# AdaLN transformer block with causal attention and top-2 mixture of experts

A Trainium2 kernel in Tile, and a series of changes to it. Each change is traced through the code, then its result is given.

The kernel first makes the modulation rows. It then runs causal attention over four batches of sixteen heads, in groups of four, and last a mixture of experts with shared experts. The query, key, value and output projections form seven products per 2x2 split through `seven`, with temporaries in single-slot tags and results in three `w` banks of PSUM. Python generators cut this work into pieces, and `weave` places pieces of a fill between the steps of the score and value work. In the attention part the order of PE and SP is fixed as the code issues it, while the other engines may be reordered. Tile slots and semaphores are assigned from the recorded reads and writes, so a read is ordered only behind writes issued before it.

## The inputs

The reference program's inputs, by name, type and shape:

~~~text
L0_attn_x: float32 [4, 512, 512]
L0_attn_Wq: float32 [512, 2048]
L0_attn_bq: float32 [2048]
L0_attn_Wk: float32 [512, 2048]
L0_attn_bk: float32 [2048]
L0_attn_Wv: float32 [512, 2048]
L0_attn_bv: float32 [2048]
L0_attn_Wo: float32 [2048, 512]
L0_attn_bo: float32 [512]
L0_ffn_gate_weight: float32 [8, 512]
L0_ffn_w_gate: float32 [8, 352, 512]
L0_ffn_w_up: float32 [8, 352, 512]
L0_ffn_w_down: float32 [8, 512, 352]
L0_ffn_sw_gate: float32 [704, 512]
L0_ffn_sw_up: float32 [704, 512]
L0_ffn_sw_down: float32 [512, 704]
L0_c: float32 [4, 512]
L0_wmod: float32 [512, 3072]
~~~

## The kernel

This version passes the check below. Parts that the changes do not touch are left out, as marked.

~~~python
from contextlib import ExitStack
import concourse.bass as bass
import concourse.tile as tile
from concourse import mybir
from concourse._compat import with_exitstack
from concourse.masks import make_causal_mask, make_identity
F32 = mybir.dt.float32
AF = mybir.ActivationFunctionType
ALU = mybir.AluOpType
AX = mybir.AxisListType
PSUM = bass.MemoryType.PSUM
P = 128
B, S, D = 4, 512, 512
H, DH = 16, 128
NE, F, NSH = 8, 352, 2
NC = D // P
NTB = S // P
GH = 4
NG = H // GH
HW = S // 2
QT = S // H
FCH = [(0, 128), (128, 128), (256, 96)]
FS = NSH * F
SCH = [(i * P, min(P, FS - i * P)) for i in range(-(-FS // P))]
EW = 2 * NC * F + len(FCH) * D
SW = 2 * NC * FS + len(SCH) * D
EGU = 2 * NC * F
TOPK = 2
CAP = B * S
NT = TOPK * B * S // P + NE - 1
NFILL = 15
NROW = NE * CAP + (NE - 1) * P
I32 = mybir.dt.int32
MASKED = -3.0e38
EPS = 1e-5
SA, CA, GA, SB, CB, GB = range(6)
# ... lines 37 to 55 left out
):
    nc = tc.nc
    qscale = DH**-0.5
    ENG = mybir.EngineType
    const = ctx.enter_context(tc.tile_pool(name="const", bufs=1))
    psum = ctx.enter_context(tc.tile_pool(name="psum", bufs=2, space=PSUM))
    small = ctx.enter_context(tc.tile_pool(name="small", bufs=4))
    work = ctx.enter_context(tc.tile_pool(name="work", bufs=2))
    banks = ExitStack()
    attention = True
    psum2 = banks.enter_context(tc.tile_pool(name="psum2", bufs=1, space=PSUM))
    def bank(tag, name):
        if tag in ("ps", "pt"):
            return psum.tile([P, 512], F32, tag=tag, name=name)
        bufs = {"w": 3, "po": 1}.get(tag) if attention else 2
        return psum2.tile([P, 512], F32, tag=tag, bufs=bufs, name=name)
    ident = const.tile([P, P], F32, name="ident")
    make_identity(nc, ident)
    cmask = const.tile([P, P], F32, name="cmask")
    make_causal_mask(nc, cmask, mask_val=MASKED)
    ones = const.tile([P, P], F32, name="ones")
    nc.gpsimd.memset(ones, 1.0)
    before = const.tile([P, P], F32, name="before")
# ... lines 79 to 87 left out
    rank = const.tile([P, NE], F32, name="rank")
    slot0 = const.tile([P, NE], F32, name="slot0")
    full = const.tile([P, B * NTB], F32, name="full")
    ltri = const.tile([P, NE, NE], F32, name="ltri")
    tileno = const.tile([P, NT], F32, name="tileno")
# ... lines 93 to 101 left out
    nothing = const.tile([P, P], F32, name="nothing")
    nc.gpsimd.memset(nothing, 0.0)
    dram = ctx.enter_context(tc.tile_pool(name="dram", bufs=1, space=bass.MemoryType.DRAM))
    xs = dram.tile([NROW, D], F32, name="xs")
    ys = dram.tile([NT * P, D], F32, name="ys")
    cT = const.tile([P, NC, B], F32, name="cT")
    nc.sync.dma_start(out=cT, in_=cond)
    bqT = const.tile([P, H], F32, name="bqT")
    bkT = const.tile([P, H], F32, name="bkT")
    bvT = const.tile([P, H], F32, name="bvT")
    gwT = const.tile([P, NC, NE], F32, name="gwT")
    mod = const.tile([P, 2, NC, B], F32, name="mod")
    hots = [const.tile([P, B * NTB, NE], F32, name=f"hots_{k}") for k in range(TOPK)]
    cw = [const.tile([P, B * NTB], F32, name=f"cw_{k}") for k in range(TOPK)]
    slots = [const.tile([P, B * NTB], I32, name=f"slots_{k}") for k in range(TOPK)]
    at = const.tile([P, B * NTB, NE], F32, name="at")
    seen = const.tile([P, B * NTB + 1, NE], F32, name="seen")
    nc.gpsimd.memset(seen[:, 0, :], 0.0)
    xr = dram.tile([B - 1, P, NTB * D], F32, name="xr")
    h2 = dram.tile([B, P, NC * S], F32, name="h2")
    xres = {}
    mod_rows = dram.tile([6, B, D], F32, name="mod_rows")
    cs = small.tile([P, NC, B], F32, tag="cs", bufs=1, name="cs")
    nc.scalar.activation(cs, cT, AF.Silu)
    def load_wmod(pool, tag, sec):
        wm = pool.tile([P, NC, D], F32, tag=tag, bufs=2 if tag == "kT" else 1, name=f"wm_{sec}")
        nc.sync.dma_start(
            out=wm,
            in_=wmod[:, sec * D : (sec + 1) * D].rearrange("(c p) n -> p c n", p=P),
        )
        return wm
    def modulate(sec, wm):
        pm = bank("ps", f"pm_{sec}")[:B, :]
        for c in range(NC):
            nc.tensor.matmul(
                pm, lhsT=cs[:, c, :], rhs=wm[:, c, :], start=(c == 0), stop=(c == NC - 1)
            )
        row = work.tile([B, D], F32, tag="gy", name=f"row_{sec}")
        if sec in (CA, CB):
            nc.vector.tensor_scalar_add(row, pm, 1.0)
        elif sec in (SA, SB):
            nc.vector.tensor_copy(row, pm)
        else:
            sgn = work.tile([B, D], F32, tag="gy", name=f"sgn_{sec}")
            nc.vector.tensor_scalar(sgn, pm, 0.0, 2.0, op0=ALU.is_ge, op1=ALU.mult)
            nc.vector.tensor_scalar_mul(row, pm, -1.0)
            nc.vector.tensor_max(row, row, pm)
            nc.vector.tensor_scalar_max(row, row, 0.25)
            nc.vector.tensor_scalar_add(sgn, sgn, -1.0)
            nc.vector.tensor_mul(row, row, sgn)
        if sec in (SA, CA):
            pt = bank("pt", f"pmt_{sec}")
            for c in range(NC):
                nc.tensor.transpose(
                    pt[:, c * B : (c + 1) * B], row[:, c * P : (c + 1) * P], ident[:B, :B]
                )
            nc.vector.tensor_copy(
                mod[:, sec].rearrange("p c b -> p (c b)"), pt[:, : NC * B]
            )
        else:
            nc.sync.dma_start(out=mod_rows[sec], in_=row)
    def spread(dst, sec, b=None):
        if b is None:
            src = mod_rows[sec].unsqueeze(0).to_broadcast([P, B, D])
        else:
            src = mod_rows[sec, b : b + 1, :].to_broadcast([P, D])
        nc.sync.dma_start(out=dst, in_=src)
    right = ExitStack()
    left = ExitStack()
    h2s = {}
    def normed(b, n):
        if n == 1:
            src = xh = late["first"]
        else:
            src = xres[b]
            xh = work.tile([P, NTB, D], F32, tag="xh", bufs=1, name=f"xh_{n}_{b}")
            rows = late["mod"]
        mv = small.tile([P, NTB, 2], F32, tag="mv", name=f"mv_{n}_{b}")
        for t in range(NTB):
            st = small.tile([P, 6], F32, tag="st", name=f"st_{n}_{b}_{t}")
            nc.vector.bn_stats(st, src[:, t, :])
            nc.vector.bn_aggr(mv[:, t, :], st)
            if t == 1:
                yield
        rstd = small.tile([P, NTB], F32, tag="rstd", name=f"rstd_{n}_{b}")
        nc.vector.tensor_scalar_add(rstd, mv[:, :, 1], EPS)
        nc.vector.reciprocal(rstd, rstd)
        nc.scalar.activation(rstd, rstd, AF.Sqrt)
        yield
        for t in range(NTB):
            nc.vector.tensor_scalar(
                xh[:, t, :],
                src[:, t, :],
                mv[:, t, 0:1],
                rstd[:, t : t + 1],
                op0=ALU.subtract,
                op1=ALU.mult,
            )
            if n == 2:
                nc.vector.tensor_mul(xh[:, t, :], xh[:, t, :], rows[0])
                nc.gpsimd.tensor_add(xh[:, t, :], xh[:, t, :], rows[1])
            if t == 1:
                yield
        late[b] = xh
    def load_rows_of(b):
        late["mod"] = [
            work.tile([P, D], F32, tag=f"rows{k}", bufs=1, name=f"rows{k}_{b}")
            for k in range(2)
        ]
        spread(late["mod"][0], CB, b)
        spread(late["mod"][1], SB, b)
    def turned_block(b, n, xh, c):
        pt = bank("pt", f"pln_{n}_{b}_{c}")
        for t in range(NTB):
            nc.tensor.transpose(
                pt[:, t * P : (t + 1) * P], xh[:, t, c * P : (c + 1) * P], ident
            )
        return pt
    def turn(b, c, xh, dst):
        pt = turned_block(b, 1, xh, c)
        kh, c2 = divmod(c, 2)
        dst = dst[:, 2 * kh : 2 * kh + 2, c2, :]
        pt = pt.rearrange("p (s w) -> p s w", s=2)
        scale, shift = mod[:, CA, c, b : b + 1], mod[:, SA, c, b : b + 1]
        if c2 == 0:
            nc.scalar.activation(dst, pt, AF.Identity, bias=shift, scale=scale)
        else:
            nc.vector.tensor_scalar(
                dst, pt, scale, shift, op0=ALU.mult, op1=ALU.add
            )
    def bc(a):
        return a.unsqueeze(2).to_broadcast([P, NTB, NE])
    def route(b, xh):
        def t8(tag):
            return small.tile([P, NTB, NE], F32, tag=tag, bufs=2, name=f"{tag}_{b}")
        def t1(tag):
            return small.tile([P, NTB], F32, tag=tag, bufs=2, name=f"{tag}_{b}")
        sc, red = t8("sc"), t1("red")
        hTs = {}
        def logits(c):
            pl = bank("w" if attention else "po", f"prt_{b}_{c}")[:, : NTB * NE]
            for t in range(NTB):
                nc.tensor.matmul(
# ... lines 245 to 251 left out
            if c == 0:
                nc.vector.tensor_copy(sc, pl)
            else:
                nc.vector.tensor_add(sc, sc, pl)
        for c in range(NC):
            pt = turned_block(b, 2, xh, c)
            if b + 1 < B:
                hTs[c] = work.tile([P, S], F32, tag="gy", name=f"hT_{b}_{c}")
            else:
                hTs[c] = h2s[b][:, c, :]
            nc.scalar.copy(hTs[c], pt)
            if b + 1 < B:
                nc.sync.dma_start(out=h2[b, :, c * S : (c + 1) * S], in_=hTs[c])
            if c > 0:
                logits(c - 1)
# ... lines 267 to 276 left out
        def top(k):
            best, first = t1(f"m{k}"), t1(f"f{k}")
            hot = hots[k][:, blks, :]
            nc.vector.tensor_reduce(best, sc, AX.X, ALU.max)
            nc.vector.tensor_tensor(hot, sc, bc(best), ALU.is_equal)
            nc.vector.tensor_tensor(
                hot, hot, rank.unsqueeze(1).to_broadcast([P, NTB, NE]), ALU.mult
            )
            nc.vector.tensor_reduce(first, hot, AX.X, ALU.max)
            nc.vector.tensor_tensor(hot, hot, bc(first), ALU.is_equal)
            return best, hot
        m1, hot1 = top(0)
        yield
        nc.vector.scalar_tensor_tensor(
            sc, hot1, -2.0, sc, op0=ALU.mult, op1=ALU.add
        )
        m2, hot2 = top(1)
        den = t1("den")
        nc.vector.tensor_add(den, m1, m2)
# ... lines 296 to 299 left out
        yield
        hit = t8("hit")
        nc.vector.tensor_add(hit, hot1, hot2)
        for t in range(NTB):
            k = b * NTB + t
            nc.vector.tensor_add(seen[:, k + 1, :], seen[:, k, :], hit[:, t, :])
        yield
        pr = bank("pt", f"prk_{b}")[:, : NTB * NE]
        nc.tensor.matmul(
            pr, lhsT=before, rhs=hit.rearrange("p t e -> p (t e)"), start=True, stop=False
        )
        nc.tensor.matmul(
            pr,
# ... lines 313 to 317 left out
        nc.vector.tensor_tensor(
            at[:, blks, :],
            pr.rearrange("p (t e) -> p t e", e=NE),
            slot0.unsqueeze(1).to_broadcast([P, NTB, NE]),
            ALU.add,
        )
# ... lines 324 to 341 left out
    def plan_tiles(shp):
        def t(tag, *dims, dt=F32):
            return shp.tile([P, *dims], dt, tag=tag, name=tag)
        def over(a, n):
            return a.unsqueeze(1).to_broadcast([P, n, a.shape[1]])
        def each(a, n):
            return a.unsqueeze(2).to_broadcast([P, a.shape[1], n])
        pn = bank("pt", "pn")[:, :NE]
        nc.tensor.matmul(pn, lhsT=ones, rhs=seen[:, B * NTB, :], start=True, stop=True)
        count = t("count", NE)
        nc.vector.tensor_copy(count, pn)
        begun = t("begun", NE, B * NTB)
        nc.vector.tensor_tensor(
            begun, each(count, B * NTB), over(full, NE), ALU.is_gt
        )
        tiles = t("tiles", NE)
        nc.vector.tensor_reduce(tiles, begun, AX.X, ALU.add)
        upto = t("upto", NE, NE)
        nc.vector.tensor_tensor(upto, ltri, over(tiles, NE), ALU.mult)
        ends = t("ends", NE)
        nc.vector.tensor_reduce(ends, upto, AX.X, ALU.add)
        past = t("past", NT, NE)
        nc.vector.tensor_tensor(past, each(tileno, NE), over(ends, NT), ALU.is_ge)
        which = t("which", NT)
        nc.vector.tensor_reduce(which, past, AX.X, ALU.add)
        nc.vector.tensor_scalar_min(which, which, float(NE - 1))
        expert_of = t("expert_of", NT, dt=I32)
        nc.vector.tensor_copy(expert_of, which)
        step = t("step", NE)
        nc.vector.tensor_scalar(
            step, tiles, float(-P), float(CAP), op0=ALU.mult, op1=ALU.add
        )
        nc.vector.tensor_tensor(past, past, over(step, NT), ALU.mult)
        nc.vector.tensor_reduce(which, past, AX.X, ALU.add)
        nc.vector.scalar_tensor_tensor(
            which, tileno, float(P), which, op0=ALU.mult, op1=ALU.add
        )
        row_of = t("row_of", NT, dt=I32)
        nc.vector.tensor_copy(row_of, which)
        move = t("move", NE)
        nc.vector.tensor_sub(move, ends, tiles)
        nc.vector.scalar_tensor_tensor(
            move, move, float(P), slot0, op0=ALU.mult, op1=ALU.subtract
        )
        nc.vector.tensor_add(at, at, over(move, B * NTB))
        rows = []
        for k in range(TOPK):
            mine, row, found = t("mine", B * NTB, NE), t("row", B * NTB), t(f"rows{k}", B * NTB, dt=I32)
            nc.vector.tensor_mul(mine, hots[k], at)
            nc.vector.tensor_reduce(row, mine, AX.X, ALU.add)
            nc.vector.tensor_copy(found, row)
            rows.append(found)
        return expert_of, row_of, rows
    PROD = [(0, 0), (1, 2), (6, 3), (3, 6), (4, 1), (5, 5), (2, 4)]
    def sums_of_a(eng, w):
        eng.tensor_add(w[:, 4], w[:, 2], w[:, 3])
        eng.tensor_sub(w[:, 2], w[:, 0], w[:, 2])
        eng.tensor_sub(w[:, 5], w[:, 4], w[:, 0])
        eng.tensor_sub(w[:, 6], w[:, 1], w[:, 5])
    def sums_of_b(eng, w):
        eng.tensor_sub(w[:, 4], w[:, 3], w[:, 1])
        eng.tensor_sub(w[:, 1], w[:, 1], w[:, 0])
        eng.tensor_sub(w[:, 5], w[:, 3], w[:, 1])
        eng.tensor_sub(w[:, 6], w[:, 5], w[:, 2])
    att = left.enter_context(tc.tile_pool(name="att", bufs=2))
    wts = right.enter_context(tc.tile_pool(name="wts", bufs=2, side="right"))
    def seven(name, n, mm, take):
        def product(k):
            w = bank("w", f"w{k}_{name}")[:, :n]
            mm(k - 1, w)
            return w
        def tmp(k):
            return att.tile(
                [P, n], F32, tag=f"{k}_{n}", bufs=1, name=f"{k}_{name}"
            )
        p1, u2, u3 = (tmp(k) for k in ("p1", "u2", "u3"))
        p5 = tmp("p5") if "p5" in take else None
        take["p1"](p1, product(1))
        yield
        take["11"](product(2), p1)
        yield
        take["u2"](u2, product(6), p1)
        yield
        take["u3"](u3, product(7), u2)
        yield
        w5 = product(5)
        if "p5" in take:
            take["p5"](p5, w5)
        take["22"](p5 if "p5" in take else w5, u3)
        u4 = None
        if "u4" in take:
            u4 = tmp("p1")
            take["u4"](u4, p5 if "p5" in take else w5, u2)
        yield
        take["21"](product(4), u3)
        yield
        take["12"](product(3), *((p5, u2) if u4 is None else (u4,)))
    sbk = const.tile([P, H], F32, name="sbk")
    dbk = const.tile([P, H // 2], F32, name="dbk")
    dbq = const.tile([P, H // 2], F32, name="dbq")
    def load_wq(j):
        w = wts.tile([P, 7, 2, DH], F32, tag="wq", name="wq")
        nc.sync.dma_start(out=w[:, :4].rearrange("p q c n -> p (q c n)"), in_=wq[j])
        sums_of_a(nc.gpsimd, w)
        return w
    def load_wk(i):
        w = wts.tile([P, 7, 2, DH], F32, tag="wk", name="wk")
        nc.sync.dma_start(out=w[:, :4].rearrange("p q c n -> p (q c n)"), in_=wk[i])
        sums_of_a(nc.gpsimd, w)
        return w
    def load_wv(g):
        w = wts.tile([P, 7, 2, 2 * DH], F32, tag="wv", bufs=1, name="wv")
        nc.sync.dma_start(out=w[:, :4].rearrange("p q c n -> p (q c n)"), in_=wv[g])
        sums_of_a(nc.gpsimd, w)
        return w
    def load_wo(b, g):
        w = att.tile([P, 2, 7, HW], F32, tag="wo", bufs=1, name=f"wo_{b}_{g}")
        nc.sync.dma_start(
            out=w[:, :, :4, :].rearrange("p h q n -> p h (q n)"),
            in_=wo[g].rearrange("p (h q) -> p h q", h=2),
        )
        nc.gpsimd.tensor_mul(
            w[:, :, :4, :].rearrange("p h (k s) n -> p h k (s n)", k=2),
            w[:, :, :4, :].rearrange("p h (k s) n -> p h k (s n)", k=2),
            ga_bc[b].unsqueeze(1).unsqueeze(1).to_broadcast([P, 2, 2, D]),
        )
        sums_of_b(nc.gpsimd, w.rearrange("p h q n -> p q h n"))
        return w
    def project_q(b, j, w, qT):
        def mm(i, dst):
            sa, sb_ = PROD[i]
            for c in range(2):
                nc.tensor.matmul(
                    dst,
                    lhsT=w[:, sa, c, :],
                    rhs=h7[b][:, sb_, c, :],
                    start=c == 0,
                    stop=c == 1,
                )
        tokens = qT.rearrange("p (t j) -> p t j", j=H)
        def out(r, s):
            return tokens[:, s * HW : (s + 1) * HW, j + r * (H // 2)]
        bias, d = bqT[:, j : j + 1], dbq[:, j : j + 1]
        yield from seven(
            f"q_{b}_{j}",
            HW,
            mm,
            {
                "p1": lambda o, p: nc.scalar.activation(o, p, AF.Identity, bias=bias),
                "u2": lambda o, p, u: nc.vector.tensor_add(o, p, u),
                "u3": lambda o, p, u: nc.vector.scalar_tensor_tensor(
                    o, p, d, u, op0=ALU.add, op1=ALU.add
                ),
                "22": lambda p, u3: nc.vector.tensor_add(out(1, 1), p, u3),
                "u4": lambda o, p, u2: nc.vector.tensor_add(o, p, u2),
                "21": lambda p, u3: nc.vector.tensor_sub(out(1, 0), u3, p),
                "11": lambda p, p1: nc.vector.tensor_add(out(0, 0), p, p1),
                "12": lambda p, u4: nc.vector.tensor_add(out(0, 1), p, u4),
            },
        )
    def project_k(b, g, ws2, kT):
        def mm(k, dst):
            sa, sb_ = PROD[k]
            for q in range(2):
                for c in range(2):
                    nc.tensor.matmul(
                        dst[:, q * HW : (q + 1) * HW],
                        lhsT=ws2[q][:, sa, c, :],
                        rhs=h7[b][:, sb_, c, :],
                        start=q == 0 and c == 0,
                        stop=q == 1 and c == 1,
                    )
        def out(r, s):
            return kT[:, :, r, s * HW : (s + 1) * HW]
        def by_pair(a):
            return a.rearrange("p (q n) -> p q n", q=2)
        def biased(o, p, biases, scale):
            for q in range(2):
                nc.scalar.activation(
                    o[:, q], p[:, q], AF.Identity, bias=biases[q], scale=scale
                )
        def add(o, p, u, scale=qscale):
            nc.vector.scalar_tensor_tensor(
                o, by_pair(p), scale, by_pair(u), op0=ALU.mult, op1=ALU.add
            )
# ... lines 527 to 529 left out
        def u3(o, p, u):
            biased(by_pair(o), by_pair(p), d, qscale)
            nc.gpsimd.tensor_add(o, o, u)
# ... lines 533 to 550 left out
    def halves(a):
        return a.rearrange("p (t n) -> p t n", t=2)
# ... lines 553 to 564 left out
        def out(r, s):
            return v[:, 2 * s : 2 * s + 2, r * HW : (r + 1) * HW]
# ... lines 567 to 584 left out
    def project_out(b, g, oSs, w):
# ... lines 586 to 596 left out
        def into(r, s):
            return xres[b][:, 2 * r : 2 * r + 2, s * HW : (s + 1) * HW]
        def add(eng, r, s, *terms):
            for t in terms:
                eng.tensor_add(into(r, s), into(r, s), halves(t))
        def last(p, p5, u2):
            add(nc.vector, 0, 1, p)
            add(nc.gpsimd, 0, 1, p5, u2)
        def less(p, u3):
            nc.vector.tensor_sub(into(1, 0), into(1, 0), halves(p))
            add(nc.gpsimd, 1, 0, u3)
        def first(p, p1):
            add(nc.vector, 0, 0, p)
            add(nc.gpsimd, 0, 0, p1)
# ... lines 611 to 625 left out
    QO = [i * (i + 1) // 2 * P for i in range(NTB)]
    KO = [0, 512, 896, 1152]
    def scores(name, u, h, qT, kT, prob):
        rsum = small.tile([P, NTB], F32, tag="rsum", name=f"rsum_{name}")
        for i in range(NTB):
# ... lines 631 to 641 left out
            nmax = small.tile([P, 1], F32, tag="nmax", name=f"nmax_{name}_{i}")
# ... lines 643 to 647 left out
            if i + 1 == NTB:
                nc.vector.reciprocal(rsum, rsum)
                for k in range(NTB):
                    blk = prob[:, QO[k] : QO[k] + (k + 1) * P]
                    nc.scalar.mul(blk, blk, rsum[:, k : k + 1])
            else:
                yield
    def attend(name, u, h, prob, v, oS):
        probT = att.tile([P, 10 * P], F32, tag="probT", bufs=1, name=f"probT_{name}")
        for js in ((0,), (1,), (2, 3)):
            pt = bank("pt", f"ppt_{name}_{js[0]}")
            at = 0
            for j in js:
                for i in range(j, NTB):
                    nc.tensor.transpose(
                        pt[:, at : at + P],
                        prob[:, QO[i] + j * P : QO[i] + (j + 1) * P],
                        ident,
                    )
                    at += P
            dst = probT[:, KO[js[0]] : KO[js[0]] + at]
            if js[0] != 1:
                nc.vector.tensor_copy(dst, pt[:, :at])
            else:
                nc.scalar.copy(dst, pt[:, :at])
            yield
        po = bank("po", f"po_{name}")
        for j in range(NTB):
            nc.tensor.matmul(
                po[:, j * P :],
                lhsT=v()[:, j, u * DH : (u + 1) * DH],
                rhs=probT[:, KO[j] : KO[j] + (NTB - j) * P],
                start=(j == 0),
                stop=(j == NTB - 1),
            )
        nc.scalar.activation(
            oS[:, u % 2 : 4 : 2, :],
            po.rearrange("p (s n) -> p s n", s=2),
            AF.Identity,
            bias=bvT[:, h : h + 1],
        )
        if u % 2 == 1:
            sums_of_a(nc.gpsimd, oS)
    h7, ga_bc, late = {}, {}, {}
    def load_first(b):
        late["first"] = work.tile([P, NTB, D], F32, tag="xh", bufs=1, name=f"xh_1_{b}")
        nc.sync.dma_start(
            out=late["first"], in_=x[b].rearrange("(t p) d -> p t d", p=P)
        )
    def load_x(b):
        xres[b] = work.tile([P, NTB, D], F32, tag="xres", bufs=1, name=f"xres_{b}")
        nc.sync.dma_start(out=xres[b], in_=x[b].rearrange("(t p) d -> p t d", p=P))
    load_first(0)
    wm = load_wmod(att, "v", SA)
    wm2 = load_wmod(att, "kT", CA)
    for dst, src in ((bqT, bq), (bkT, bk), (bvT, bv), (gwT, router)):
        nc.sync.dma_start(out=dst, in_=src)
    wk_t = [load_wk(0), load_wk(1)]
    wq_t = [load_wq(0), load_wq(1)]
    wv_t = [load_wv(0)]
    nc.vector.tensor_scalar_mul(sbk, bkT, qscale)
    nc.vector.tensor_sub(dbk, sbk[:, 1:H:2], sbk[:, 0:H:2])
    nc.vector.tensor_sub(dbq, bqT[:, H // 2 :], bqT[:, : H // 2])
    def quadrants(b):
        h7[b] = att.tile([P, 7, 2, HW], F32, tag="h7", bufs=1, name=f"h7_{b}")
        for c in range(NC):
            turn(b, c, late["first"], h7[b])
            if c == NC - 1:
                sums_of_b(nc.vector, h7[b])
            else:
                yield
    def load_ga(b):
        ga_bc[b] = att.tile([P, D], F32, tag="ga_bc", bufs=1, name=f"ga_bc_{b}")
        spread(ga_bc[b], GA, b)
    def with_bias(b):
        gbo = work.tile([P, D], F32, tag="gy", name=f"gbo_{b}")
        nc.sync.dma_start(out=gbo, in_=bo.to_broadcast([P, D]))
        nc.gpsimd.tensor_mul(gbo, gbo, ga_bc[b])
        for t in range(NTB):
            nc.gpsimd.tensor_add(xres[b][:, t, :], xres[b][:, t, :], gbo)
    NGB = B * NG
    kTs, vs, oSs, wos, qTs = {}, {}, {}, {}, {}
    def next_k(G):
        b, g = divmod(G, NG)
        kTs[G] = att.tile([P, 2, 2, S], F32, tag="kT", name=f"kT_{b}_{g}")
        yield from project_k(b, g, [wk_t.pop(0), wk_t.pop(0)], kTs[G])
        if G + 1 < NGB:
            wk_t.extend(load_wk(2 * ((g + 1) % NG) + q) for q in range(2))
    def next_q(b, j):
        if j == 0:
            qTs[b] = att.tile([P, H * S], F32, tag="qT", bufs=1, name=f"qT_{b}")
        yield from project_q(b, j, wq_t.pop(0), qTs[b])
        if j + 2 < H // 2 or b + 1 < B:
            wq_t.append(load_wq((j + 2) % (H // 2)))
    def queries(b):
        return in_order(*(next_q(b, j) for j in range(H // 2)))
    def next_v(G):
        b, g = divmod(G, NG)
        vs[G] = att.tile([P, NTB, GH * DH], F32, tag="v", bufs=1, name=f"v_{G}")
        yield from project_v(b, g, wv_t.pop(0), vs[G])
        if G + 1 < NGB:
            wv_t.append(load_wv((g + 1) % NG))
    def next_o(G):
        yield from project_out(*divmod(G, NG), oSs.pop(G), wos.pop(G))
        if (G + 1) % NG:
            wos[G + 1] = load_wo(*divmod(G + 1, NG))
    def first_half(G, u, prob):
        b, g = divmod(G, NG)
        yield from scores(f"{G}_{u}", u, g * GH + u, qTs[b], kTs[G], prob)
    def second_half(G, u, prob):
        if u % 2 == 0:
            oSs.setdefault(G, []).append(
                att.tile([P, 7, HW], F32, tag="oS", bufs=3, name=f"oS_{G}_{u}")
            )
        h = G % NG * GH + u
        yield from attend(f"{G}_{u}", u, h, prob, lambda: vs[G], oSs[G][-1])
    def second_norm(b):
        yield from normed(b, 2)
        nc.sync.dma_start(out=xr[b], in_=xres[b].rearrange("p t d -> p (t d)"))
        yield
        yield from route(b, late[b])
    def by_turns(*gens):
        gens = list(gens)
        while gens:
            for gen in list(gens):
                if next(gen, gens) is gens:
                    gens.remove(gen)
                yield
    def steps_of(gen, n):
        for _ in range(n):
            next(gen)
            yield
    def in_order(*gens):
        for gen in gens:
            while next(gen, gens) is not gens:
                yield
            yield
    def steps(gen, n):
        for k in range(n):
            next(gen)
            if k + 1 < n:
                yield
    def weave(main, n, fill, count):
        done = 0
        for k in range(n):
            next(main, None)
            while done * n < count * (k + 1):
                done += 1
                next(fill, None)
    def drain(gen):
        for _ in gen:
            pass
    SEVEN = 7
    def rest_of_modulation():
        mods = [GA, SB, CB, GB]
        wm = load_wmod(work, "xh", mods[0])
        while mods:
            yield
            modulate(mods[0], wm)
            if mods.pop(0) == GA:
                load_x(0)
                load_ga(0)
                with_bias(0)
                wos[0] = load_wo(0, 0)
            if mods:
                wm = load_wmod(work, "xh", mods[0])
            yield
    with tc.manual_schedule(engines={ENG.PE, ENG.SP}):
        modulate(SA, wm)
        modulate(CA, wm2)
        drain(normed(0, 1))
        drain(quadrants(0))
        drain(next_k(0))
        fill = by_turns(next_v(0), rest_of_modulation())
        weave(queries(0), 8 * SEVEN, fill, 2 * SEVEN + 1)
        drain(fill)
        pending = None
        fill = iter(())
        for G in range(NGB):
            b, g = divmod(G, NG)
            for u in range(GH):
                prob = att.tile([P, 10 * P], F32, tag="prob", name=f"prob_{G}_{u}")
                parts = [first_half(G, u, prob)]
                if pending is not None:
                    parts.append(second_half(*pending))
                pending = (G, u, prob)
                if u == 0:
                    if g == 0 and b > 0:
                        fill, count = next_o(G - 1), SEVEN
                    elif g == 0:
                        fill, count = next_k(G + 1), 2
                    elif g == 1 and b > 0:
                        fill, count = by_turns(next_k(G + 1), late["second"]), 2 * SEVEN
                    elif g < 3:
                        fill, count = next_k(G + 1), SEVEN
                    else:
                        fill, count = iter(()), 0
                elif g == 0:
                    if u == 1 and b > 0:
                        late["second"] = second_norm(b - 1)
                        fill = by_turns(next_k(G + 1), steps(late["second"], SEVEN))
                    count = 5 if b > 0 else (0, 2, 2, 1)[u]
                elif u == 1:
                    fill, count = next_v(G), 9
                elif u == 2:
                    fill, count = next_o(G - 1), 5
                    if g == 3 and b + 1 < B:
                        fill, count = by_turns(fill, quadrants(b + 1)), SEVEN + NC
                    elif g == 2 and b + 1 < B:
                        fill, count = by_turns(fill, normed(b + 1, 1)), SEVEN
                elif g == 3 and b + 1 < B:
                    fill, count = next_k(G + 1), SEVEN
                else:
                    count = 4
                main = by_turns(*parts)
                next(parts[0])
                weave(main, 4 * len(parts), fill, count)
                if u == 3 or g * u > 0 and u < 2 or u == 0 and G > 0 or g == 3:
                    drain(fill)
                    fill = iter(())
                if g == 3 and u == 3 and b + 1 < B:
                    long = in_order(second_half(*pending), next_v(G + 1))
                    weave(queries(b + 1), 8 * SEVEN, long, 4 + SEVEN)
                    pending = None
                if b + 1 < B:
                    if (g, u) == (2, 0):
                        load_first(b + 1)
                if b > 0 and (g, u) == (0, 1):
                    load_ga(b)
                    wos[G] = load_wo(b, 0)
                if b > 0 and (g, u) == (0, 3):
                    load_x(b)
                    with_bias(b)
# ... lines 881 to 883 left out
                if 0 <= k < NFILL:
                    nc.sync.dma_start(
                        out=xs[k * n * P : (k + 1) * n * P, :].rearrange(
                            "(p n) (c w) -> p (n c) w", p=P, w=P
                        ),
                        in_=nothing.unsqueeze(1).to_broadcast([P, n * NC, P]),
                    )
            if G == NGB - 1:
                right.close()
        shp = right.enter_context(tc.tile_pool(name="shared", bufs=1, side="right"))
        ws = shp.tile([P, 2 * NC * FS], F32, name="ws")
        nc.sync.dma_start(out=ws, in_=wshr[:, : 2 * NC * FS])
        drain(second_half(*pending))
        drain(next_o(NGB - 1))
    left.close()
    banks.close()
    moe = left.enter_context(tc.tile_pool(name="moe", bufs=2, reuse_waits="tile"))
    attention = False
    psum2 = banks.enter_context(tc.tile_pool(name="psum3", bufs=2, space=PSUM))
    gb_bc = moe.tile([P, B, D], F32, tag="gb_bc", bufs=1, name="gb_bc")
    sgu = ws.rearrange("p (w c f) -> p w c f", w=2, c=NC)
    sdn = moe.tile([P, len(SCH), D], F32, tag="sdn", bufs=1, name="sdn")
    def shared_hidden(b, k):
# ... lines 907 to 918 left out
        sg = moe.tile([P, S], F32, tag="sg", name=f"sg_{b}_{k}")
        nc.scalar.activation(sg[:fn, :], pg[:fn, :], AF.Silu)
        hid = moe.tile([P, S], F32, tag="hid", bufs=len(SCH) + 1, name=f"hid_{b}_{k}")
        nc.vector.tensor_mul(hid[:fn, :], sg[:fn, :], pu[:fn, :])
        return hid
    def shared_down(b, hids):
        for t in range(NTB):
# ... lines 926 to 935 left out
            sy = work.tile([P, D], F32, tag="gy", name=f"sy_{bt}")
# ... lines 937 to 940 left out
    wgu = [moe.tile([P, EGU], F32, tag=f"wgu{j}", bufs=1, name=f"wgu{j}") for j in range(2)]
    wdn = [moe.tile([P, EW - EGU], F32, tag=f"wdn{j}", bufs=1, name=f"wdn{j}") for j in range(2)]
    expert = {}
    def other(i):
        if i < 2:
            return {}
        return dict(
            cond=expert[i] != expert[i - 2]
        )
    def load_in(i):
        expert[i] = e = nc.sync.value_load(
            expert_of[0:1, i : i + 1], min_val=0, max_val=NE - 1
        )
        nc.sync.dma_start(
            out=wgu[i % 2],
            in_=wexp[bass.ds(e, 1), :, :EGU].rearrange("o p w -> p (o w)"),
            **other(i),
        )
    def load_rows(i):
        r = nc.sync.value_load(row_of[0:1, i : i + 1], min_val=0, max_val=NROW - P)
        xt = moe.tile([P, D], F32, tag="xt", bufs=3, name=f"xt_{i}")
        nc.sync.dma_start(out=xt, in_=xs[bass.ds(r, P), :])
        return xt
    def load_down(i):
        e = expert[i]
        nc.sync.dma_start(
            out=wdn[i % 2],
            in_=wexp[bass.ds(e, 1), :, EGU:].rearrange("o p w -> p (o w)"),
            **other(i),
        )
    def tile_in(i, xt):
        pt = bank("pt", f"pxt_{i}")
        for c in range(NC):
            nc.tensor.transpose(
                pt[:, c * P : (c + 1) * P], xt[:, c * P : (c + 1) * P], ident
            )
        xT = moe.tile([P, NC, P], F32, tag="xT", name=f"xT_{i}")
        nc.vector.tensor_copy(xT.rearrange("p c s -> p (c s)"), pt)
        return xT
    def tile_hidden(i, xT):
# ... lines 981 to 992 left out
        sg = moe.tile([P, F], F32, tag="tsg", name=f"tsg_{i}")
        nc.scalar.activation(sg, pg[:, :F], AF.Silu)
        ht = moe.tile([P, F], F32, tag="ht", name=f"ht_{i}")
        nc.vector.tensor_mul(ht, sg, pu[:, :F])
        return ht
    def tile_turn(i, ht):
        pt = bank("pt", f"pht_{i}")
        for k, (f0, fn) in enumerate(FCH):
            nc.tensor.transpose(pt[:fn, k * P : (k + 1) * P], ht[:, f0 : f0 + fn], ident)
        hT_t = moe.tile([P, len(FCH), P], F32, tag="hTt", name=f"hTt_{i}")
        nc.vector.tensor_copy(
            hT_t[:, 0:2, :].rearrange("p k s -> p (k s)"), pt[:, : 2 * P]
        )
        nc.scalar.copy(hT_t[:96, 2, :], pt[:96, 2 * P : 3 * P])
        return hT_t
    def tile_down(i, hT_t):
# ... lines 1009 to 1017 left out
        yt = moe.tile([P, D], F32, tag="yt", name=f"yt_{i}")
        nc.scalar.copy(yt, py)
        return yt
    def keep(i, yt):
        nc.sync.dma_start(out=ys[i * P : (i + 1) * P, :], in_=yt)
    half = B // 2
    def finish(bt):
        b, t = divmod(bt, NTB)
        nc.sync.dma_start(out=out[b, t * P : (t + 1) * P, :], in_=xres[b][:, t, :])
    y_sb = []
    def fetch(n, bt):
        if not y_sb:
            y_sb.append(work.tile([P, 2, TOPK, D], F32, tag="xh", bufs=1, name="y_sb"))
        y = y_sb[0][:, n % 2]
        for k in range(TOPK):
            nc.gpsimd.indirect_dma_start(
                out=y[:, k, :],
                out_offset=None,
                in_=ys,
                in_offset=bass.IndirectOffsetOnAxis(ap=rows[k][:, bt : bt + 1], axis=0),
            )
    def combine(n, bt):
        b, t = divmod(bt, NTB)
        y1, y2 = (y_sb[0][:, n % 2, k, :] for k in range(TOPK))
        nc.vector.tensor_scalar_mul(y1, y1, cw[0][:, bt : bt + 1])
        nc.vector.scalar_tensor_tensor(
            y2, y2, cw[1][:, bt : bt + 1], y1, op0=ALU.mult, op1=ALU.add
        )
        nc.vector.tensor_mul(y2, y2, gb_bc[:, b, :])
        nc.gpsimd.tensor_add(xres[b][:, t, :], xres[b][:, t, :], y2)
        if b < half:
            finish(bt)
    with tc.manual_schedule(engines={ENG.PE, ENG.DVE, ENG.Activation, ENG.SP}):
        def load_h2(b):
            h2s[b] = moe.tile([P, NC, S], F32, tag="h2", bufs=2, name=f"h2s_{b}")
            nc.sync.dma_start(out=h2s[b].rearrange("p c s -> p (c s)"), in_=h2[b])
        load_h2(0)
        nc.sync.dma_start(
            out=sdn.rearrange("p k d -> p (k d)"), in_=wshr[:, 2 * NC * FS :]
        )
        spread(gb_bc, GB)
        load_h2(1)
        for b in range(B - 1):
            xres[b] = moe.tile([P, NTB, D], F32, tag=f"xr{b}", bufs=1, name=f"xr_{b}")
            nc.sync.dma_start(out=xres[b].rearrange("p t d -> p (t d)"), in_=xr[b])
        steps = [(b, k) for b in range(B) for k in range(len(SCH))]
        first, rest = steps[: len(steps) // 2], steps[len(steps) // 2 :]
        hids = {b: [] for b in range(B)}
        def shared(b, k):
            hids[b].append(shared_hidden(b, k))
            if k == 0 and b % half > 0:
                shared_down(b - 1, hids.pop(b - 1))
        for n, step in enumerate(first):
            shared(*step)
            if n == 0:
                for _ in normed(B - 1, 2):
                    pass
                xh = late[B - 1]
            elif n == 2:
                h2s[B - 1] = moe.tile([P, NC, S], F32, tag="h2b", bufs=1, name="h2s_last")
                routing = route(B - 1, xh)
                next(routing)
            elif 2 < n < 7:
                drain(steps_of(routing, (1, 1, 1, 4)[n - 3]))
            elif n == 7:
                drain(routing)
                expert_of, row_of, rows = plan_tiles(shp)
                load_h2(2)
            elif n == 8:
                load_in(0)
                load_in(1)
                load_down(0)
                load_down(1)
            elif n == 10:
                xts = {0: load_rows(0), 1: load_rows(1)}
        shared_down(half - 1, hids.pop(half - 1))
# ... lines 1094 to 1111 left out
        for n, step in enumerate(rest):
            if n == 0:
                fetch(0, order[0])
                fetch(1, order[1])
            elif n <= len(order) // 2:
                for m in (2 * n - 2, 2 * n - 1):
                    combine(m, order[m])
# ... lines 1119 to 1125 left out
def kernel(**inputs):
# ... lines 1127 to 1130 left out
    def per_head(v):
        return v.reshape(H, DH).T
    def by_chunk(w):
        e, k, n = w.shape
        c = -(-k // P)
        full = np.zeros((e, c * P, n), w.dtype)
        full[:, :k] = w
        return full.reshape(e, c, P, n).transpose(0, 2, 1, 3).reshape(e, P, c * n)
    def chunked(w):
        return w.T.reshape(NC, P, w.shape[0]).transpose(1, 0, 2)
    def by_quadrant(w, r):
        n = w.shape[-1]
        w = w.reshape(2, 2, P, 2, r, n)
        return w.transpose(4, 2, 3, 0, 1, 5).reshape(r, P, 8 * n)
# ... lines 1145 to 1147 left out
    given = {
# ... lines 1149 to 1155 left out
        ),
        "wo": wo_h.reshape(NG, 2, 2, DH, 2, HW)
        .transpose(0, 3, 1, 2, 4, 5)
        .reshape(NG, P, 8 * HW),
        "bq": per_head(a["attn_bq"]),
        "bk": per_head(a["attn_bk"]),
        "bv": per_head(a["attn_bv"]),
        "bo": a["attn_bo"].reshape(1, D),
        "cond": chunked(a["c"]),
        "wmod": a["wmod"],
# ... lines 1166 to 1185 left out
    for name, v in given.items():
        v = np.ascontiguousarray(v)
        arrays[f"in_{name}_dram"] = v
        args.append(
            nc.dram_tensor(
# ... lines 1191 to 1193 left out
    args.append(nc.dram_tensor("out_0_dram", (B, S, D), F32, kind="ExternalOutput").ap())
# ... lines 1195 to 1199 left out
~~~

## The check

Each version is built for the chip and then run in the instruction-level simulator with its race detector on. The run must end, and the outputs must be finite and agree with the reference within bounds. A version can fail by a data race (a PSUM bank conflict among them), a semaphore race, a deadlock, NaN or inf, wrong values, a read of memory that it has not written, or a refusal by the build. The simulator fills memory that was never written with NaN and refuses most reads of bytes that still belong to an earlier tile. Tile gives a tile its slot at its first write; tiles of one tag take their slots in the order in which the code first writes them, while other ready work may be reordered; a deadlock over slots is found when the kernel is built.

## Change 1, to the kernel above

~~~diff
--- before.py
+++ after.py
@@ -773,10 +773,6 @@
                 if next(gen, gens) is gens:
                     gens.remove(gen)
                 yield
-    def steps_of(gen, n):
-        for _ in range(n):
-            next(gen)
-            yield
     def in_order(*gens):
         for gen in gens:
             while next(gen, gens) is not gens:
@@ -848,7 +844,7 @@
                         fill = by_turns(next_k(G + 1), steps(late["second"], SEVEN))
                     count = 5 if b > 0 else (0, 2, 2, 1)[u]
                 elif u == 1:
-                    fill, count = next_v(G), 9
+                    fill, count = next_v(G), SEVEN
                 elif u == 2:
                     fill, count = next_o(G - 1), 5
                     if g == 3 and b + 1 < B:
@@ -1078,9 +1074,9 @@
                 routing = route(B - 1, xh)
                 next(routing)
             elif 2 < n < 7:
-                drain(steps_of(routing, (1, 1, 1, 4)[n - 3]))
+                next(routing)
             elif n == 7:
-                drain(routing)
+                next(routing)
                 expert_of, row_of, rows = plan_tiles(shp)
                 load_h2(2)
             elif n == 8:
~~~

The change deletes `steps_of`, advances `routing` by one `next` at each of steps 3 to 7, and lowers the count for `next_v(G)` from 9 to `SEVEN`. Two things are to be checked: whether `route(B - 1, xh)` has issued all its writes to `seen` and `at` before `plan_tiles` reads them, and whether `next_v(G)` has written all of `vs[G]` before `attend` issues its reads.

`routing` gets six `next` calls, at steps 2 to 7. The kernel above makes 1 + 1 + 1 + 1 + 4 = 8 bare calls before its drain, and each must end at a yield. So `route` has at least eight yields, and `plan_tiles` now runs with it suspended at the sixth. The rest of `route` is then never issued. That is a fault, but the `pn` matmul stands on PE behind all of the attention.

At `G = 1`, `u = 1`, `weave` takes steps 0 to 7 of `main`. `scores` ends at step 4; `attend` builds `probT` at steps 1, 3 and 5 and issues its `po` matmuls at step 6. By then a count of 7 has advanced `next_v(1)` ceil(7 * 6 / 8) = 6 times.

`take["12"]` is the seventh piece of `seven`; its quadrant `out(0, 1)` is `v[:, 2:4, 0:256]`. The matmuls for `j` 2 and 3 read columns 0 to 127 there. The tag `v` has one slot, so those bytes still belong to group 0's tile, and a chip would use its old values.

Verdict: it reads memory that it has not written, or goes out of bounds.

Result: the version read memory that it had not written, or went out of bounds.

~~~text
RuntimeError: Attempt to read data for sbuf tensor v_1_1235 (id: 177) accessed memory that's potentially conflicting with
  - v_0_399 (line 746, id: 63)
~~~

## Change 2, to the kernel above

~~~diff
--- before.py
+++ after.py
@@ -757,7 +757,7 @@
     def second_half(G, u, prob):
         if u % 2 == 0:
             oSs.setdefault(G, []).append(
-                att.tile([P, 7, HW], F32, tag="oS", bufs=3, name=f"oS_{G}_{u}")
+                att.tile([P, 7, HW], F32, tag="oS", name=f"oS_{G}_{u}")
             )
         h = G % NG * GH + u
         yield from attend(f"{G}_{u}", u, h, prob, lambda: vs[G], oSs[G][-1])
~~~

The change drops `bufs=3` from the `oS` tiles, so that the tag takes the two slots of the `att` pool. Two things are to be checked: whether `next_o(G - 1)` can release an `oS` slot for the first write of `second_half(G, 0)`, and whether no matmul ordered on PE before that release waits for the `po` bank which that write empties.

Each group writes two `oS` tiles, started at `u` 0 and 2. Group 0's pair fills both slots until `project_out` has made its last product from `oSs.pop(G)`. That work, `next_o(0)`, is the fill of `G = 1`, `u = 2`. The first write of group 1's tile is the activation of `second_half(1, 0)`, issued one head earlier, at `u = 1`. It reads `po` and waits for a slot.

At `u = 2`, `main` reaches the `po` matmuls of `second_half(1, 1)` at step 6 of steps 0 to 7. With a count of 5, `weave` has issued ceil(5 * 6 / 8) = 4 of the seven pieces of `next_o(0)`. Products 5, 4 and 3 stand behind those matmuls in PE's fixed order. The tag `po` has one bank.

So the activation waits for an `oS` slot, and the slot waits for the last products. These stand behind head 1's `po` matmuls, which wait for the bank that the activation must empty. The circle is closed.

Verdict: it deadlocks.

Result: the version deadlocked.

~~~text
DeadlockException: Deadlock detected!
Tile oS_1_0_1252 (needed by I-1331, InstActivation from kernel.py::683) is waiting for a slot of tag 'oS' of pool 'att' (bufs=2); all of that tag's slots are held by oS_0_0_899, oS_0_2_1055.
Tile po_1_1_1410 (needed by I-1411, InstMatmult from kernel.py::676) is waiting for a slot of tag 'po' of pool 'psum2' (bufs=1); all of that tag's slots are held by po_1_0_1326.
Tile wo_0_1_1472 (needed by I-1473, InstDMACopy from kernel.py::459) is waiting for a slot of tag 'wo' of pool 'att' (bufs=1); all of that tag's slots are held by wo_0_0_500.
If the tiles on a line above must be live at the same time, raise bufs= for their tag or give some of them another tag.
  line 1195, in kernel: with tile.TileContext(nc) as tc:
~~~

## Change 3, to the kernel above

~~~diff
--- before.py
+++ after.py
@@ -430,7 +430,7 @@
         take["22"](p5 if "p5" in take else w5, u3)
         u4 = None
         if "u4" in take:
-            u4 = tmp("p1")
+            u4 = tmp("u4")
             take["u4"](u4, p5 if "p5" in take else w5, u2)
         yield
         take["21"](product(4), u3)
@@ -708,6 +708,7 @@
     nc.vector.tensor_scalar_mul(sbk, bkT, qscale)
     nc.vector.tensor_sub(dbk, sbk[:, 1:H:2], sbk[:, 0:H:2])
     nc.vector.tensor_sub(dbq, bqT[:, H // 2 :], bqT[:, : H // 2])
+    bo_bc = const.tile([P, D], F32, name="bo_bc")
     def quadrants(b):
         h7[b] = att.tile([P, 7, 2, HW], F32, tag="h7", bufs=1, name=f"h7_{b}")
         for c in range(NC):
@@ -721,8 +722,7 @@
         spread(ga_bc[b], GA, b)
     def with_bias(b):
         gbo = work.tile([P, D], F32, tag="gy", name=f"gbo_{b}")
-        nc.sync.dma_start(out=gbo, in_=bo.to_broadcast([P, D]))
-        nc.gpsimd.tensor_mul(gbo, gbo, ga_bc[b])
+        nc.gpsimd.tensor_mul(gbo, bo_bc, ga_bc[b])
         for t in range(NTB):
             nc.gpsimd.tensor_add(xres[b][:, t, :], xres[b][:, t, :], gbo)
     NGB = B * NG
@@ -757,7 +757,7 @@
     def second_half(G, u, prob):
         if u % 2 == 0:
             oSs.setdefault(G, []).append(
-                att.tile([P, 7, HW], F32, tag="oS", bufs=3, name=f"oS_{G}_{u}")
+                att.tile([P, 7, HW], F32, tag="oS", name=f"oS_{G}_{u}")
             )
         h = G % NG * GH + u
         yield from attend(f"{G}_{u}", u, h, prob, lambda: vs[G], oSs[G][-1])
@@ -773,10 +773,6 @@
                 if next(gen, gens) is gens:
                     gens.remove(gen)
                 yield
-    def steps_of(gen, n):
-        for _ in range(n):
-            next(gen)
-            yield
     def in_order(*gens):
         for gen in gens:
             while next(gen, gens) is not gens:
@@ -806,6 +802,7 @@
             modulate(mods[0], wm)
             if mods.pop(0) == GA:
                 load_x(0)
+                nc.sync.dma_start(out=bo_bc, in_=bo.to_broadcast([P, D]))
                 load_ga(0)
                 with_bias(0)
                 wos[0] = load_wo(0, 0)
@@ -831,38 +828,42 @@
                 if pending is not None:
                     parts.append(second_half(*pending))
                 pending = (G, u, prob)
-                if u == 0:
-                    if g == 0 and b > 0:
-                        fill, count = next_o(G - 1), SEVEN
-                    elif g == 0:
-                        fill, count = next_k(G + 1), 2
-                    elif g == 1 and b > 0:
-                        fill, count = by_turns(next_k(G + 1), late["second"]), 2 * SEVEN
+                if u == 0 and g == 0 and b > 0:
+                    fill, count = next_o(G - 1), SEVEN
+                elif u == 0 and g == 0:
+                    fill, count = next_k(G + 1), 2
+                elif u == 1 and g == 0 and b > 0:
+                    late["second"] = second_norm(b - 1)
+                    fill = by_turns(next_k(G + 1), steps(late["second"], SEVEN))
+                    count = 5
+                elif g == 0:
+                    count = (0, 2, 2, 2)[u] if b == 0 else 5
+                elif u == 0:
+                    if g == 1 and b > 0:
+                        fill, count = late["second"], SEVEN
                     elif g < 3:
-                        fill, count = next_k(G + 1), SEVEN
-                    else:
-                        fill, count = iter(()), 0
-                elif g == 0:
-                    if u == 1 and b > 0:
-                        late["second"] = second_norm(b - 1)
-                        fill = by_turns(next_k(G + 1), steps(late["second"], SEVEN))
-                    count = 5 if b > 0 else (0, 2, 2, 1)[u]
+                        keys = next_k(G + 1)
+                        fill, count = steps(keys, 3), 3
                 elif u == 1:
-                    fill, count = next_v(G), 9
+                    fill, count = in_order(next_v(G), next_o(G - 1)), 2 * SEVEN
+                elif g < 3:
+                    if u == 2:
+                        if g == 1 and b > 0:
+                            keys = next_k(G + 1)
+                        fill = keys
+                        if g == 2 and b + 1 < B:
+                            fill = by_turns(fill, normed(b + 1, 1))
+                    count = 4
+                elif b + 1 == B:
+                    count = 0
                 elif u == 2:
-                    fill, count = next_o(G - 1), 5
-                    if g == 3 and b + 1 < B:
-                        fill, count = by_turns(fill, quadrants(b + 1)), SEVEN + NC
-                    elif g == 2 and b + 1 < B:
-                        fill, count = by_turns(fill, normed(b + 1, 1)), SEVEN
-                elif g == 3 and b + 1 < B:
-                    fill, count = next_k(G + 1), SEVEN
+                    fill, count = in_order(quadrants(b + 1), next_k(G + 1)), NC
                 else:
-                    count = 4
+                    count = SEVEN
                 main = by_turns(*parts)
                 next(parts[0])
                 weave(main, 4 * len(parts), fill, count)
-                if u == 3 or g * u > 0 and u < 2 or u == 0 and G > 0 or g == 3:
+                if u == 3 or (g == 0 and u == 0 and b > 0) or (g > 0 and u < 2):
                     drain(fill)
                     fill = iter(())
                 if g == 3 and u == 3 and b + 1 < B:
@@ -1078,9 +1079,9 @@
                 routing = route(B - 1, xh)
                 next(routing)
             elif 2 < n < 7:
-                drain(steps_of(routing, (1, 1, 1, 4)[n - 3]))
+                next(routing)
             elif n == 7:
-                drain(routing)
+                next(routing)
                 expert_of, row_of, rows = plan_tiles(shp)
                 load_h2(2)
             elif n == 8:
~~~

The change reorders the fill work of the attention loop, splits `next_k` around other projections, cuts `oS` to two slots, gives `u4` its own tag and keeps `bo` in `bo_bc`. Two things are to be checked: whether `next_o(G - 1)` frees an `oS` slot for `second_half(G, 0)` without a cycle, and whether the single-slot `seven` temporaries of a paused `keys` are free when `next_v` first writes that tag.

For `g > 0`, `next_o(G - 1)` is now drained at `u == 1`; for `g == 0` it is drained at `u == 0`. The `po` matmuls of `second_half(G, 0)` are issued at `u == 1`, and the next `po` user comes at `u == 2`. The rest of `next_o(G - 1)` stands before that user on PE, so it can free both `oS` slots. There is no cycle here.

At `G = 1`, `u = 0`, `steps(keys, 3)` stops after `take["u2"]`. The keys' `u2` stays live, because the fourth piece adds it into `u3`, and `keys` resumes only at `u = 2`. Quadrants of `kT` and `v` both have 512 columns, so they share the one slot of `u2_512`, and `u2` of `next_v(1)` waits. Products 6 and 7 of `next_v(1)` hold two of the three `w` banks, since `u3` needs `u2`. The third stays with product 5, or with product 4 where `take["p5"]` has copied 5 out, because "22" and "21" need `u3`. The next product stops PE, with the keys' product 7, which `u2` waits for, behind it.

`route` also gets six advances in place of eight and a drain, a second fault; the deadlock is met first, at build.

Verdict: it deadlocks.

Result: the version deadlocked.

~~~text
DeadlockException: Deadlock detected!
Tile wv_1264 (needed by I-1265, InstDMACopy from kernel.py::454) is waiting for a slot of tag 'wv' (without tag= or offset=, a tile's tag is its name) of pool 'wts' (bufs=1); all of that tag's slots are held by wv_748.
Tile u2_v_0_1_1197 (needed by I-1225, InstTensorTensor from kernel.py::573) is waiting for a slot of tag 'u2_512' of pool 'att' (bufs=1); all of that tag's slots are held by u2_k_0_2_1114.
Tile w3_v_0_1_1258 (needed by I-1259, InstMatmult from kernel.py::558) is waiting for a slot of tag 'w' of pool 'psum2' (bufs=3); all of that tag's slots are held by w4_v_0_1_1247, w6_v_0_1_1220, w7_v_0_1_1226.
If the tiles on a line above must be live at the same time, raise bufs= for their tag or give some of them another tag.
  line 1196, in kernel: with tile.TileContext(nc) as tc:
~~~

## Change 4, to the kernel above

~~~diff
--- before.py
+++ after.py
@@ -175,7 +175,12 @@
         else:
             src = xres[b]
             xh = work.tile([P, NTB, D], F32, tag="xh", bufs=1, name=f"xh_{n}_{b}")
-            rows = late["mod"]
+            rows = [
+                work.tile([P, D], F32, tag=f"rows{k}", bufs=1, name=f"rows{k}_{b}")
+                for k in range(2)
+            ]
+            spread(rows[0], CB, b)
+            spread(rows[1], SB, b)
         mv = small.tile([P, NTB, 2], F32, tag="mv", name=f"mv_{n}_{b}")
         for t in range(NTB):
             st = small.tile([P, 6], F32, tag="st", name=f"st_{n}_{b}_{t}")
~~~

The change makes `normed` allocate `rows0` and `rows1` and issue their two `spread` loads itself, in place of taking the tiles from `late["mod"]`. Two things are to be checked: whether the single slots of `rows0` and `rows1` come free for these loads without a cycle through the fixed SP order, and whether `mod_rows[CB]` and `mod_rows[SB]` are written before the loads read them.

`rows0` and `rows1` keep the shape, tags and `bufs=1` of `load_rows_of`, so `work` does not grow. A pair's readers are the four `tensor_mul` on VectorE and four `tensor_add` on GpSimd in `normed`. `steps(late["second"], SEVEN)` covers all four pieces of `normed`, and `u == 3` drains it, long before the next pair's loads. Those readers need their own two loads, `xres[b]` and the `xh` slot, whose earlier users stand ahead on PE. Nothing they need comes from SP behind the next loads. A tile of `load_rows_of` holds a slot only for its own load, since `normed` no longer takes `late["mod"]`. The last pair, that of `normed(B - 1, 2)`, is loaded in the expert part; the SP loads ahead of it there, of `h2`, `sdn`, `gb_bc` and `xr`, wait for nothing that this `normed` makes. No cycle forms.

`rest_of_modulation` runs `modulate` for `SB` and `CB`, which writes `mod_rows[sec]`, and `drain(fill)` ends it before the `for G` loop. The first `second_norm` starts at `b = 1`. The Trainium skill's page "DMA: Bandwidth & Descriptors" says that one queue does not order two DMAs; the completion semaphore does. `mod_rows` is a tile, so the earlier write is recorded and each load waits for it.

Verdict: it passes the check.

Result: the version passed the check.
